# A change to a kernel

A Trainium2 kernel in raw Bass. Each change is traced through the code before it is run; then its result is given, and at the end why.

## The inputs

From the reference program:

~~~python
kernel_name = 'mk_gnn_preln_d2_gnn_r8_310ea3'
~~~

The reference program's inputs, by name, type and shape:

~~~text
x: float32 [6250, 64]
src: int32 [206250]
dst: int32 [206250]
L0_gnn_W1: float32 [64, 128]
L0_gnn_b1: float32 [128]
L0_gnn_W2: float32 [128, 128]
L0_gnn_b2: float32 [128]
L0_gnn_W3: float32 [128, 128]
L0_gnn_b3: float32 [128]
L0_gnn_W4: float32 [128, 64]
L0_gnn_b4: float32 [64]
L1_gnn_WM1: float32 [64, 128]
L1_gnn_bM1: float32 [128]
L1_gnn_WM2: float32 [128, 128]
L1_gnn_bM2: float32 [128]
L1_gnn_WM3: float32 [128, 64]
L1_gnn_bM3: float32 [64]
L1_gnn_WU1: float32 [128, 128]
L1_gnn_bU1: float32 [128]
L1_gnn_WU2: float32 [128, 128]
L1_gnn_bU2: float32 [128]
L1_gnn_WU3: float32 [128, 64]
L1_gnn_bU3: float32 [64]
~~~

## The kernel

This version passes the check below. Parts that the changes do not touch are left out, as marked.

~~~python
import numpy as np
import concourse.bass as bass
from concourse import mybir
from contextlib import ExitStack, contextmanager
FP32 = mybir.dt.float32
BF16 = mybir.dt.bfloat16
I32 = mybir.dt.int32
I16 = mybir.dt.int16
FP32R = mybir.dt.float32r
FP16 = mybir.dt.float16
U16 = mybir.dt.uint16
U8 = mybir.dt.uint8
# ... lines 13 to 47 left out
PIECE = 7
# ... lines 49 to 96 left out
        cut = sb("cut", [P, 1])
# ... lines 98 to 592 left out
RAW_RING = 4
WIDE_RING = 3
AHEAD = 2
EXPAND = counts_of(["pool"] * AHEAD + [("dve", "act")[(e % PIECES) % 2] for e in range(AHEAD, BLOCKS * PIECES)]
# ... lines 597 to 601 left out
LAST_PIECE = [LATER + ORDER[LATER:].index((b, PIECES - 1)) for b in range(BLOCKS)]
# ... lines 603 to 617 left out
def earlier(other, step, b):
    here = place(step, b), STEPS.index(step)
    return sum((place(other, c), STEPS.index(other)) < here for c in range(BLOCKS))
# ... lines 621 to 626 left out
def net(nc, sems, dram, xres, sums, hT, edges, seen_sums, ident, W, Bc, left, out, hints, checked_all, general_path):
    general_sync, general_gpsimd, general_vector, general_scalar, general_tensor = general_path
    with Phase(nc, "net", sems) as ph:
# ... lines 630 to 633 left out
        raw = [sb(f"raw{i}", [P, 4, PIECE, P], U8) for i in range(RAW_RING)]
        expanded = [sb(f"wide{i}", [P, 4, PIECE, P], FP32R) for i in range(WIDE_RING)]
# ... lines 636 to 650 left out
        cut = [hT[:, (2 + i) * 512:(3 + i) * 512].rearrange("p (w f) -> p w f", f=H) for i in range(2)]
# ... lines 652 to 669 left out
        raw_in = [ph.sem(f"raw_in{i}") for i in range(RAW_RING)]
        grown = {e: ph.sem(f"grown_by_{e}") for e in ("act", "dve", "pool")}
# ... lines 672 to 675 left out
        own_added = ph.sem("p1_own_added")
# ... lines 677 to 697 left out
        def nb(e):
            return size(ORDER[e][0])
        def size(b):
            return windows(b).stop - windows(b).start
        def lanes(b):
            t = 1 if size(b) % 2 else 2
            return t * F, size(b) // t * P
        def across(buffer, i, b):
            cols = lanes(b)[1]
            return buffer[:, 0:cols] if cols <= 2 * P else spare[:, i * 3 * P:i * 3 * P + cols]
        def by_turn(ap, b):
            return ap.rearrange("p (t j) f -> p j t f", t=lanes(b)[0] // F)
        def turned_view(ap, b):
            return ap[:, 0:size(b) * F].rearrange("p (j t f) -> p j t f", t=lanes(b)[0] // F, f=F)
        def halves(b):
            n = size(b)
            return (n, 0) if BLOCK_AT[b] % 2 else (n - n // 2, n // 2)
        def features_of(w, rows):
            return flat_sums[:, w * FX + 1 - w % 2:w * FX + 1 - w % 2 + rows]
        def half(b):
            return slice(2 * P * (b % 2), 2 * P * (b % 2 + 1))
        def slot(b, j):
            at = j if BLOCK_AT[b] % 2 else (j % 2) * halves(b)[0] + j // 2
            return slice(at * P, (at + 1) * P)
        def own_tiles(e):
            b, i = e // PIECES, e % PIECES
            return [(w - BLOCK_AT[b], w % PIECE) for w in range(BLOCK_AT[b], BLOCK_AT[b + 1]) if w // PIECE == i]
        own_pieces = [e for e in pieces(0) if own_tiles(e)]
        def expand(eng, issue, e):
            eng.wait_ge(raw_in[e % RAW_RING], 16 * (e // RAW_RING + 1))
            if e in own_pieces:
                eng.wait_ge(own_added, own_pieces.index(e) + 1)
            if e >= WIDE_RING:
                eng.wait_ge(used, e - WIDE_RING + 1)
            n = nb(e)
            return issue(expanded[e % WIDE_RING][:, 0:n, :, :].rearrange("p w a d -> p (w a d)"),
                         raw[e % RAW_RING][:, 0:n, :, :].rearrange("p w a d -> p (w a d)"))
        def store(sp, b):
            w = windows(b)
            sp.wait_ge(r_ready, b + 1)
            sp.dma_start(out[:, w.start * F:w.stop * F].rearrange("p (w f) -> p w f", f=F), xres[:, w, :]).then_inc(stored, 16)
        def flag(eng):
            eng.wait_ge(checked_all, 1)
            return eng.value_load(left[0:1, 0:1], min_val=0, max_val=1)
        with nc.Block() as block:
            @block.sync
            def _(sp):
                for e in range(2 * BLOCKS * PIECES):
                    if e >= RAW_RING:
                        engine, n = EXPAND[e - RAW_RING]
                        sp.wait_ge(grown[engine], n)
                    b, i = ORDER[e]
                    w = windows(b)
                    sp.dma_start(raw[e % RAW_RING][:, 0:nb(e), :, :].rearrange("p w a d -> p w (a d)"),
                                 dram["counts"][i, :, w, :]
                                 ).then_inc(raw_in[e % RAW_RING], 16)
                    if e >= LATER + 4 * PIECES and e % PIECES == 0:
                        store(sp, b - 4)
                for b in range(BLOCKS - 4, BLOCKS - 2):
                    store(sp, b)
                def last_stores():
                    for b in range(BLOCKS - 2, BLOCKS):
                        store(sp, b)
                    sp.wait_ge(stored, 16 * BLOCKS)
                general_sync(sp, flag(sp), last_stores)
            @block.gpsimd
            def _(pool):
                nc.gpsimd.memset(ones[:, :], 1.0).then_inc(check_consts, 1)
                nc.gpsimd.iota(node[:, :], [[P, NW]], TAG, 1, allow_small_or_imprecise_dtypes=True).then_inc(check_consts, 1)
                nc.gpsimd.iota(own[:, :], [[P, NW]], 0, 1, allow_small_or_imprecise_dtypes=True).then_inc(check_consts, 1)
                done = [0]
                def link(ins):
                    done[0] += 1
                    ins.then_inc(pool_steps, 1)
                    pool.wait_ge(pool_steps, done[0])
                def add_own(b):
                    for e in pieces(0)[b * PIECES:(b + 1) * PIECES]:
                        if e not in own_pieces:
                            continue
                        pool.wait_ge(raw_in[e % RAW_RING], 16 * (e // RAW_RING + 1))
                        for j, k in own_tiles(e):
# ... lines 779 to 784 stand in the diff
                    link(nc.gpsimd.tensor_copy(source, edges[:, w, :, 1]))
                    link(nc.gpsimd.tensor_tensor(source, source, own[:, w, None].broadcast_to([P, PIECE, RUN]), ALU.subtract))
                    link(nc.gpsimd.tensor_scalar(inside, source, 0.0, None, ALU.is_equal))
                    link(nc.gpsimd.tensor_copy(source, edges[:, w, :, 0]))
                    link(nc.gpsimd.tensor_tensor(source, source, inside, ALU.mult))
                    for half in (32, 16, 8, 4, 2):
                        link(nc.gpsimd.tensor_tensor(tagged[:, :, :, 0:half], tagged[:, :, :, 0:half], tagged[:, :, :, half:2 * half],
                                                     ALU.add))
                    nc.gpsimd.tensor_tensor(tally[:, 0:2, w], tagged[:, :, :, 0], tagged[:, :, :, 1], ALU.add).then_inc(tallied, 1)
                    pool.wait_ge(tallied, i + 1)
                nc.gpsimd.tensor_copy(ident_8[:, :], ident[:, :]).then_inc(check_consts, 1)
                pool.wait_ge(check_consts, 4)
                pool.wait_ge(check_consts, 4)
# ... lines 798 to 805 stand in the diff
                    if EXPAND[e][0] == "pool":
                        expand(pool, nc.gpsimd.tensor_copy, e).then_inc(grown["pool"], 1)
                general_gpsimd(pool, flag(pool))
            @block.vector
            def _(dve):
                v = nc.vector
                def grow(e):
                    expand(dve, v.tensor_copy, e).then_inc(grown["dve"], 1)
                v.memset(eps[:, :], 1e-5).then_inc(eps_set, 1)
                def bias0(b):
                    n = windows(b).stop - windows(b).start
                    dve.wait_ge(product_b, b + 1)
                    if b >= 2:
                        dve.wait_ge(split_done, b - 1)
                    v.tensor_tensor(biased[b % 2][:, 0:n, :], ps_mid[b % 2][:, 0:n * P].rearrange("p (w f) -> p w f", f=H),
                                    Bc["L0_gnn_b2r"][:, None, :].broadcast_to([P, n, H]), ALU.add).then_inc(biased_ready, 1)
                    dve.wait_ge(biased_ready, b + 1)
                    if b >= 2:
                        dve.wait_ge(high_done, b - 1)
                    v.tensor_scalar(cut[b % 2][:, 0:n, :].bitcast(I32), biased[b % 2][:, 0:n, :].bitcast(I32), -4096, None,
                                    ALU.bitwise_and).then_inc(cut_ready, 1)
                def split0(b):
                    w = windows(b)
                    n = w.stop - w.start
                    dve.wait_ge(high_done, b + 1)
                    v.scalar_tensor_tensor(first[:, w, H:2 * H], biased[b % 2][:, 0:n, :], 0.0, first[:, w, 0:H].bitcast(FP32),
                                           ALU.max, ALU.subtract).then_inc(split_done, 1)
                for s in range(BLOCKS + 1):
                    if s < BLOCKS:
                        bias0(s)
                    if s:
                        split0(s - 1)
                def split_weights():
                    twice = W["L1_gnn_WM1_twice"]
                    v.tensor_scalar(wm_high[:, :], twice[:, :].bitcast(I32), -4096, None, ALU.bitwise_and).then_inc(wm_ready, 1)
                    dve.wait_ge(wm_ready, 1)
                    v.tensor_copy(wm[0][:, :], wm_high[:, :].bitcast(FP32)).then_inc(wm_ready, 1)
                    v.tensor_tensor(wm[1][:, :], twice[:, :], wm_high[:, :].bitcast(FP32), ALU.subtract).then_inc(wm_ready, 1)
                def take_x(b):
                    n = size(b)
                    dve.wait_ge(used, PIECES * (b + 1))
                    if b:
                        dve.wait_ge(product3, b)
                    else:
                        dve.wait_ge(product_a, BLOCKS)
                    v.tensor_copy(xT[:, 0:n * P], ps_lo[(b + 1) % 2][:, 0:n * P]).then_inc(x_half, 1)
                    dve.wait_ge(x_half, b + 1)
                    v.tensor_tensor(xT[:, 0:n * P], xT[:, 0:n * P], ps_hi[(b + 1) % 2][:, 0:n * P], ALU.add).then_inc(x_ready, 1)
                def spread(row, b):
                    return stats[:, row, 0:size(b), None].broadcast_to([P, size(b), F])
                def flat(ap, b):
                    return ap[:, 0:size(b) * F].rearrange("p (w f) -> p w f", f=F)
                def centre(b):
                    w, n = windows(b), size(b)
                    dve.wait_ge(x1_turned, b + 1)
                    v.tensor_tensor(by_turn(xres[:, w, :], b), by_turn(xres[:, w, :], b), turned_view(ps_check, b), ALU.add).then_inc(x1_ready, 1)
                    dve.wait_ge(x1_ready, b + 1)
                    v.tensor_reduce(stats[:, 0, 0:n], by_turn(xres[:, w, :], b), AX.X, ALU.add).then_inc(n_sum, 1)
                    dve.wait_ge(n_sum, b + 1)
                    v.tensor_scalar(stats[:, 1, 0:n], stats[:, 0, 0:n], 1.0 / F, None, ALU.mult).then_inc(n_mean, 1)
                    dve.wait_ge(n_mean, b + 1)
                    if b:
                        dve.wait_ge(h1_turned, b)
                    v.tensor_tensor(flat(h1, b), by_turn(xres[:, w, :], b), spread(1, b), ALU.subtract).then_inc(n_centre, 1)
                def sum_squares(b):
                    dve.wait_ge(n_square, b + 1)
                    v.tensor_reduce(stats[:, 2, 0:size(b)], flat(squares, b), AX.X, ALU.add).then_inc(n_sqsum, 1)
                def scale(b):
                    n = size(b)
                    dve.wait_ge(n_root, b + 1)
                    v.reciprocal(stats[:, 4, 0:n], stats[:, 3, 0:n]).then_inc(n_inv, 1)
                    dve.wait_ge(n_inv, b + 1)
                    v.scalar_tensor_tensor(flat(h1, b), flat(h1, b), 0.0, spread(4, b), ALU.max, ALU.mult).then_inc(n_done, 1)
                def take_h1(b):
                    rows, cols = lanes(b)
                    dve.wait_ge(h1_turned, b + 1)
                    if b == 0:
                        dve.wait_ge(split_done, BLOCKS)
                    else:
                        dve.wait_ge(h1_upper, b)
# ... lines 886 to 959 left out
                for p in range(2 * LATER):
# ... lines 961 to 966 left out
                    if p - 1 in LAST_PIECE:
                        take_z(LAST_PIECE.index(p - 1))
# ... lines 969 to 980 left out
                    if p + AHEAD < 2 * LATER and EXPAND[p + AHEAD][0] == "dve":
                        grow(p + AHEAD)
# ... lines 983 to 1002 left out
            def _(act):
                def grow(e):
                    expand(act, lambda to, x: nc.scalar.activation(to, x, ACT.Identity), e).then_inc(grown["act"], 1)
# ... lines 1006 to 1070 left out
                for p in range(2 * LATER):
# ... lines 1072 to 1098 left out
                    if p + AHEAD < 2 * LATER and EXPAND[p + AHEAD][0] == "act":
                        grow(p + AHEAD)
# ... lines 1101 to 1114 left out
            def _(pe):
# ... lines 1116 to 1152 left out
                def use1(e):
                    b, i = ORDER[e]
                    engine, count = EXPAND[e]
                    pe.wait_ge(grown[engine], count)
# ... lines 1157 to 1162 left out
                    n = nb(e)
                    for k in range(PIECE):
                        c = i * PIECE + k
                        for ps, lo in ((ps_hi, 0), (ps_lo, H)):
                            last = nc.tensor.matmul(ps[(b + 1) % 2][:, 0:n * P], first[:, c, lo:lo + H],
                                                    expanded[e % WIDE_RING][:, 0:n, k, :], start=(c == 0), stop=(c == NW - 1))
                    last.then_inc(used, 1)
                def use2(e):
                    b, i = ORDER[e]
                    engine, count = EXPAND[e]
                    pe.wait_ge(grown[engine], count)
# ... lines 1174 to 1182 left out
                    n = nb(e)
                    for k in range(PIECE):
                        c = i * PIECE + k
                        last = nc.tensor.matmul(ps_z[b % 4][:, 0:n * P], second[:, c, :], expanded[e % WIDE_RING][:, 0:n, k, :],
# ... lines 1187 to 1631 left out
~~~

## The check

Each version is built for the chip and then run in the instruction-level simulator with its race detector on. The run must end, and the outputs must be finite and agree with the reference within bounds. A version can fail by a data race, a semaphore race, a deadlock, NaN or inf, wrong values, a read of memory that it has not written, or a refusal by the build. The simulator fills memory that was never written with NaN and refuses most reads of bytes that still belong to an earlier tile.

## Change 1, to the kernel above

~~~diff
--- before.py
+++ after.py
@@ -779,6 +779,13 @@
                             tile = raw[e % RAW_RING][:, j, k, :].bitcast(I32)
                             last = nc.gpsimd.tensor_tensor(tile, tile, ident_8[:, :].bitcast(I32), ALU.add)
                         last.then_inc(own_added, 1)
+                def expand_by_nodes(e):
+                    pool.wait_ge(raw_in[e], 16)
+                    if e in own_pieces:
+                        pool.wait_ge(own_added, own_pieces.index(e) + 1)
+                    for j in range(nb(e)):
+                        last = nc.gpsimd.tensor_copy(expanded[e][:, j, :, :], raw[e][:, j, :, :])
+                    return last
                 def tally_keys(i):
                     w = slice(i * PIECE, (i + 1) * PIECE)
                     inside, source = tagged[:, 0, :, :], tagged[:, 1, :, :]
@@ -798,8 +805,8 @@
                 for b in range(BLOCKS):
                     add_own(b)
                     if b == 0:
-                        expand(pool, nc.gpsimd.tensor_copy, 0).then_inc(grown["pool"], 1)
-                        expand(pool, nc.gpsimd.tensor_copy, 1).then_inc(grown["pool"], 1)
+                        for e in range(AHEAD):
+                            expand_by_nodes(e).then_inc(grown["pool"], 1)
                     if 1 <= b <= PIECES:
                         tally_keys(b - 1)
                 for e in pieces(1):
~~~

### Trace

1. Hunk 1 adds `expand_by_nodes(e)` on the Pool queue. It waits on `raw_in[e]` and perhaps `own_added`, then issues `nb(e)` copies from `raw[e][:, j, :, :]` (U8) to `expanded[e][:, j, :, :]` (FP32R), and returns the last one. Hunk 2 replaces the two `expand(pool, nc.gpsimd.tensor_copy, 0/1)` calls in the `b == 0` branch with a loop over `range(AHEAD)`. Each trip puts one `then_inc(grown["pool"], 1)` on the returned instruction.

2. Trips and indices. `AHEAD = 2`, so e = 0, 1. The old indices were `e % RAW_RING` and `e % WIDE_RING` with rings of 4 and 3, which give 0 and 1. The new direct `raw[e]` and `expanded[e]` name the same buffers. No index leaves the lists.

3. Waits. The old wait was `16 * (e // RAW_RING + 1)`, which is 16 for both e. The new wait is `pool.wait_ge(raw_in[e], 16)`, the same value, and 16 is the full count of one DMA. The own-piece wait keeps its form. The dropped branch `if e >= WIDE_RING` never applied to e = 0 or 1. No wait was lost.

4. Own tiles for block 0. `own_tiles(0)` takes b = 0, i = 0 and yields block 0's windows with `w // 7 == 0`. A block has at most 4 windows, the second dimension of `raw`, so all of them fall in piece 0 as long as the block starts at window 0. Thus e = 0 is the first own piece, and its wait is `own_added >= 1`. `add_own(0)` is issued before the copies and supplies that increment. Piece 1 has no own tile in block 0, so only `raw_in[1]` is needed. The queue cannot stall on itself here.

5. Coverage. The old copy wrote `[:, 0:n, :, :]` with n = `nb(e)`, flattened to n·7·128 elements per partition. The new copies write j = 0..n−1, each 7·128 = 896 elements. Taking n = 4 as the largest case, j = 0 covers 0..895, j = 1 covers 896..1791, j = 2 covers 1792..2687 and j = 3 covers 2688..3583, the same 3584 elements. `use1` reads `expanded[...][:, 0:n, k, :]` with the same n from `nb(e)`, so no unwritten element is reached.

6. Operand legality. Both sides are SBUF, the shape is [P, 7, 128] on each, and the partition dimension stays in dim 0. `tensor_copy` from U8 to FP32R on Pool is the conversion already used. The output dtype is still FP32R, and byte values are small integers, so the numbers match the old copy. Each FP32R slice starts at a multiple of 3584 bytes relative to its tile, which keeps element alignment.

7. Only the last copy increments `grown["pool"]`. Can PE read `expanded[0][:, 0, ...]`, or can the DMA for e = 4 overwrite `raw[0]`, while copy j = 0 is unfinished? The Trainium skill's GPSIMD engine reference says an instruction completes only when all eight cores are done, its writes having landed. It also says each core starts N+1 only after finishing its share of N. Core k serves its own 16 partitions in every one of the copies. Completion of the last copy on all eight cores therefore implies that every core has finished its share of the earlier ones.

8. Do the copies depend on each other across cores? The slices at different j are disjoint, and no copy reads another's output. The preceding in-place adds write `raw[0]` on the same partitions, and the `own_added` wait stands between them and the copies. For e = 1 the copies touch `raw[1]` and `expanded[1]`, which no earlier Pool instruction shown here writes. The stale-byte warning about other cores' partitions finds nothing to apply to.

9. Semaphore counts. `grown["pool"]` still gets one increment for piece 0 and one for piece 1, matching the two `"pool"` entries that open `EXPAND`. The sync queue for e = 4 waits on `EXPAND[0]`, which is pool count 1, so it issues after piece 0's last copy. For e = 5 it waits on count 2. The next increment of `raw_in[0]` comes from e = 4, behind the Pool wait for 16 on it, so no foreign increment can meet that wait.

10. Names. `expand_by_nodes` takes `e` as a parameter, and its `last` is local. The loop variable `e` in the Pool body is reassigned later by `for e in pieces(1):`, and `add_own` has its own `e`. `nb(e)` is at least 1, so `last` is bound.

11. Weighing. No wait, count, slice or value changes; only the number of Pool instructions does. The riskiest new access is the unsignalled copies j < n−1, read by PE and followed by the refill of `raw[0]`. They are closed by `expand_by_nodes(e).then_inc(grown["pool"], 1)` on the last copy together with per-core order. The forecast is a pass.

Verdict before the run: it passes the check (chance of passing: 95 in 100).

### Result

The version passed the check. It also gave the right result on a Trainium2 chip.

## Why change 1 passed

A near version deadlocked:

~~~text
DeadlockException: Deadlock detected!
simulate(): machine quiescent with 21 timeline(s) still parked — deadlock:
  core 0 I-11124: parked on SemWait { wait: SyncWait { sync_type: semaphore, id: 190, ant_name: Some("net_grown_by_pool"), wait_mode: sem_ge_imm, wait_value: Some(2), wait_reg: None }, receive_overhead_ns: 0 }
  core 0 I-11604: parked on SemWait { wait: SyncWait { sync_type: semaphore, id: 201, ant_name: Some("net_p1_own_added"), wait_mode: sem_ge_imm, wait_value: Some(2), wait_reg: None }, receive_overhead_ns: 35 }
[cut]
~~~

From that version to this one:

~~~diff
--- before.py
+++ after.py
@@ -782,5 +782,6 @@
                 def expand_by_nodes(e):
                     pool.wait_ge(raw_in[e], 16)
-                    pool.wait_ge(own_added, e + 1)
+                    if e in own_pieces:
+                        pool.wait_ge(own_added, own_pieces.index(e) + 1)
                     for j in range(nb(e)):
                         last = nc.gpsimd.tensor_copy(expanded[e][:, j, :, :], raw[e][:, j, :, :])
~~~

The easiest place to break was the own-count wait inside `expand_by_nodes`. The code decides the case: `own_added` is incremented once per own piece, by `last.then_inc(own_added, 1)` in `add_own`, and that increment is issued on the same Pool queue. Both expansions stand after `add_own(0)` and before `add_own(1)`. Block 0 has own tiles in piece 0 only, so only one increment has been issued by then.

The line `if e in own_pieces:` and the wait value `own_pieces.index(e) + 1` ask for 1 at e = 0 and for nothing at e = 1. The near version's `pool.wait_ge(own_added, e + 1)` asked for 2 at e = 1. The second increment could come only from a later `add_own` behind that very wait. Its message shows this: one instruction is parked on `net_p1_own_added` with wait value 2, and another on `net_grown_by_pool` with value 2, the count that the blocked expansion would have supplied. Which engines hold I-11124 and I-11604 is not printed; I-11604 is likely the Pool wait.

The other risk, copies without a signal of their own, is held by the increment on the last copy. By the Trainium skill's GPSIMD engine reference, each core finishes its share of one instruction before the next. All the copies start at the same partition, so the map of cores is the same.

The trace in hindsight. The forecast was right. Step 4 decided it: one own increment from `add_own(0)`, a wait for 1 at e = 0, and no own wait at e = 1. The near version's wait for 2 confirms that no second increment arrives by then. Step 7 rightly closed the copies that carry no increment.

Step 11 is false in "No wait, count, slice or value changes": each copy's slice goes from `0:n` to a single `j`; only their union is unchanged, as step 5 counts (4 × 896 = 3584 elements).

Steps 4, 9 and 10 rested partly on left-out definitions of `windows`, `BLOCK_AT`, `pieces`, `ORDER` and the end of `EXPAND`. The simulator pass settles those for the simulator, and the separate chip run gave the right result.

To carry over. When a shared expansion helper is rewritten for particular pieces, check that each own-count wait on the queue that makes the own-count increments (here Pool) asks only for increments already issued ahead of it on that queue, counted by position in `own_pieces` and not by piece number.
